# Moving part of the weighted-row products in the preparation phase from VectorE to ScalarE, with the product semaphore split per weight

A Trainium2 kernel in raw Bass, reviewed for correctness before it was run.

## The reference

~~~python
import numpy as np
import jax
import jax.numpy as jnp
def _softmax(x, axis=-1):
    return jax.nn.softmax(x, axis=axis)
def _gelu(x):
    return jax.nn.gelu(x, approximate=True)
def _silu(x):
    return jax.nn.silu(x)
def _sigmoid(x):
    return jax.nn.sigmoid(x)
def _layernorm(x, axis=-1, eps=1e-5):
    m = jnp.mean(x, axis=axis, keepdims=True)
    v = jnp.var(x, axis=axis, keepdims=True)
    return (x - m) / jnp.sqrt(v + eps)
def _scatter_add(tgt, idx, src, axis=0):
    return tgt.at[idx].add(src)
def _segment_sum(src, seg, n):
    return jax.ops.segment_sum(src, seg, n)
kernel_name = 'mk_adj_resnorm_d2_adj_128_f85322'
def setup_inputs(seed: int = 0):
    np.random.seed(seed)
    _w = jnp.asarray
    def _rec_inputs():
        import jax
        import jax.numpy as jnp
        _gk = jax.random.key(seed)
        x = -0.000929 + 1 * jax.random.normal(jax.random.fold_in(_gk, 1), (8192, 128), jnp.float32)
        _a = jax.random.bernoulli(jax.random.fold_in(_gk, 2), 0.00195312, (8192, 8192))
        _a = jnp.logical_or(_a, jnp.swapaxes(_a, -1, -2))
        _a = jnp.logical_or(_a, jnp.eye(8192, dtype=bool))
        _af = _a.astype(jnp.float32)
        adj = _af
        return x, adj
    x, adj = _rec_inputs()
    def _L0_gnn_setup():
        import jax, jax.numpy as jnp
        import numpy as np
        N, EMB, HID = (8192, 128, 128)
        key = jax.random.key(seed)
        k1, k2, k3, k4, k5, k6, k7, k8 = jax.random.split(key, 8)
        inlayer = jax.random.normal(k1, (N, EMB), dtype=jnp.float32)
        inlayer2 = jax.random.normal(k2, (N, 2 * EMB), dtype=jnp.float32)
        adj_mat = jax.random.randint(k3, (N, N), 0, 2).astype(jnp.float32)
        W1 = jax.random.normal(k4, (HID, 2 * EMB), dtype=jnp.float32) / np.sqrt(2 * EMB)
        w2 = jax.random.normal(k5, (HID,), dtype=jnp.float32) / np.sqrt(HID)
        b2 = jax.random.normal(k6, (), dtype=jnp.float32) * 0.01
        w3 = jax.random.normal(k7, (HID,), dtype=jnp.float32) / np.sqrt(HID)
        b3 = jax.random.normal(k8, (), dtype=jnp.float32) * 0.01
        return {'inlayer': inlayer, 'inlayer2': inlayer2, 'adj_mat': adj_mat, 'W1': W1, 'w2': w2, 'b2': b2, 'w3': w3, 'b3': b3}
    _L0_gnn_all = _L0_gnn_setup()
    _L0_gnn_in = {k: v for k, v in _L0_gnn_all.items() if k in ('inlayer2', 'W1', 'w2', 'b2', 'w3', 'b3', )}
    del _L0_gnn_all
    def _L1_gnn_setup():
        import jax, jax.numpy as jnp
        import numpy as np
        N = 8192
        D = 128
        EDGE_P = 0.005
        key = jax.random.key(seed)
        kx, ka, kb = jax.random.split(key, 3)
        x = jax.random.normal(kx, (N, D), dtype=jnp.float32)
        adj = (jax.random.uniform(ka, (N, N)) < EDGE_P).astype(jnp.float32)
        adj = jnp.maximum(adj, jnp.eye(N, dtype=jnp.float32))
        beta = jax.random.uniform(kb, (1,), dtype=jnp.float32)
        return {'x': x, 'adj': adj, 'beta': beta}
    _L1_gnn_all = _L1_gnn_setup()
    _L1_gnn_in = {k: v for k, v in _L1_gnn_all.items() if k in ('beta', )}
    del _L1_gnn_all
    return {
        "x": x,
        "adj": adj,
        "L0_gnn_inlayer2": _L0_gnn_in["inlayer2"],
        "L0_gnn_W1": _L0_gnn_in["W1"],
        "L0_gnn_w2": _L0_gnn_in["w2"],
        "L0_gnn_b2": _L0_gnn_in["b2"],
        "L0_gnn_w3": _L0_gnn_in["w3"],
        "L0_gnn_b3": _L0_gnn_in["b3"],
        "L1_gnn_beta": _L1_gnn_in["beta"],
    }
def reference(x, adj, L0_gnn_inlayer2, L0_gnn_W1, L0_gnn_w2, L0_gnn_b2, L0_gnn_w3, L0_gnn_b3, L1_gnn_beta):
    import jax
    import jax.numpy as jnp
    def _L0_gnn_ref(inlayer, inlayer2, adj_mat, W1, w2, b2, w3, b3):
        import jax, jax.numpy as jnp
        import numpy as np
        N, EMB, HID = (8192, 128, 128)
        in_fts = jnp.einsum('ne,he->nh', inlayer2, W1)
        f1 = in_fts @ w2 + b2
        f2 = in_fts @ w3 + b3
        logits = f1[:, None] + f2[None, :]
        logits = adj_mat * logits
        bias_mat = -1000000000.0 * (1.0 - (adj_mat > 0).astype(jnp.float32))
        coefs = jax.nn.softmax(jax.nn.leaky_relu(logits, 0.01) + bias_mat, axis=1)
        vals = coefs @ inlayer
        return vals
    def _L1_gnn_ref(x, adj, beta):
        import jax, jax.numpy as jnp
        import numpy as np
        N = 8192
        D = 128
        EDGE_P = 0.005
        norm2 = jnp.linalg.norm(x, axis=1, keepdims=True)
        cos = beta[0] * (x @ x.T) / (norm2 @ norm2.T + 1e-07)
        masked = cos + (1.0 - adj) * -1000000000.0
        P = jax.nn.softmax(masked, axis=1)
        return P @ x
    x = _layernorm(x + _L0_gnn_ref(x, L0_gnn_inlayer2, adj, L0_gnn_W1, L0_gnn_w2, L0_gnn_b2, L0_gnn_w3, L0_gnn_b3), axis=-1)
    x = _layernorm(x + _L1_gnn_ref(x, adj, L1_gnn_beta), axis=-1)
    return x
_drawn_inputs = setup_inputs
def setup_inputs(seed=0):
    import zlib
    import numpy as np
    out = dict(_drawn_inputs(seed))
    spreads = {}
    factors = {}
    for name, (base, spread) in spreads.items():
        noise = np.random.default_rng([zlib.crc32(name.encode()), seed]).standard_normal(out[name].shape)
        drawn = base * np.exp(spread * noise) if base else spread * noise
        out[name] = jnp.asarray(drawn.astype(out[name].dtype))
    for name, factor in factors.items():
        out[name] = (out[name] * factor).astype(out[name].dtype)
    return out
~~~

## The kernel before

This version passed the check below.

Parts that the change does not touch are left out, as marked.

~~~python
from contextlib import ExitStack
import numpy as np
import concourse.bass as bass
from concourse import mybir
F32 = mybir.dt.float32
BF16 = mybir.dt.bfloat16
F16 = mybir.dt.float16
U16 = mybir.dt.uint16
U8 = mybir.dt.uint8
ALU = mybir.AluOpType
ACT = mybir.ActivationFunctionType
AX_X = mybir.AxisListType.X
ds = bass.ds
P = 128
N = 8192
D = 128
E2 = 256
JT = N // P
BLK = 512
NB = N // BLK
TB = BLK // P
GJ = 2
NG = JT // GJ
GW = GJ * BLK
CJ = 16
NC = JT // CJ
CG = CJ // GJ
BITS = 16
WPT = P // BITS
WB = BLK // BITS
SJ = 4
NS = JT // SJ
OFF = 2 * NS // NC
XA = D + 1
M0 = 4 * XA
M1 = 264
ONE = 7
HI = 8
LO = HI + D
M1N = M1 - ONE
PC = 8
SLOPE = 0.01
EPS = 1e-5
COS_EPS = 1e-7
BIG = 2.0 ** 100
TINY = 2.0 ** -100
XS = 32.0
MR = 4
AHEAD = 4
E0 = 12
E1 = 6
XR = 3 * D
def wait(eng, sem, value):
    if isinstance(value, int) and value <= 0:
        return
    eng.wait_ge(sem, value)
def build_program(nc, x, adj, in2, w1, w2, b2, w3, b3, beta, ident_d, powers_d, out):
# ... lines 58 to 61 left out
    f1_dram = nc.dram_tensor("f1_scratch", (JT, P), F32, kind="Internal").ap()
    f1_blocks = f1_dram.rearrange("(b t) p -> b (t p)", t=TB)
    xs_dram = nc.dram_tensor("x1_scratch", (N, XR), F32, kind="Internal").ap()
    xs_rows = xs_dram.rearrange("(t p) d -> p t d", p=P)
    with ExitStack() as whole:
        def keep(name, shape, dtype):
            return whole.enter_context(nc.sbuf_tensor(name, shape, dtype))
# ... lines 69 to 75 left out
        f = dict(
# ... lines 77 to 90 left out
            s_open=whole.enter_context(nc.semaphore("s_open0")),
            s_step=whole.enter_context(nc.semaphore("s_step0")),
            s_x=whole.enter_context(nc.semaphore("s_x")),
            s_pow=whole.enter_context(nc.semaphore("s_pow0")),
            s_rn=whole.enter_context(nc.semaphore("s_rn")),
            s_hi=whole.enter_context(nc.semaphore("s_hi0")),
            s_st=whole.enter_context(nc.semaphore("s_st")),
        )
        with ExitStack() as first:
            def sb(name, shape, dtype):
                return first.enter_context(nc.sbuf_tensor(name, shape, dtype))
            t = dict(
# ... lines 103 to 108 left out
                words=first.enter_context(nc.psum_tensor("words", [P, 2, 512], F32)),
                s_adj=[first.enter_context(nc.semaphore(name)) for name in ("s_adj_a", "s_adj_b")],
                s_read=first.enter_context(nc.semaphore("s_read")),
                f1_next=sb("f1_next", [P, BLK], F32),
                s_f1row=first.enter_context(nc.semaphore("s_f1row")),
                s_bits=first.enter_context(nc.semaphore("s_bits")),
# ... lines 115 to 121 left out
def load_adj(nc, sp, t, adj_rows, b, c):
    s = c % 2
    wait(sp, t["s_read"], b * NS + (c - 1))
    sp.dma_start(t["stage"][:, s * TB * SJ * P:(s + 1) * TB * SJ * P].rearrange("p (t c) -> p t c", t=TB),
                 adj_rows[b + c // NS, :, :, c % NS * SJ * P:(c % NS + 1) * SJ * P]).then_inc(t["s_adj"][s], 16)
def pack_load(nc, pe, t, b, q):
    s, chunk = q % 2, q // (NS // NC) % 2
    stage16 = t["stage"][:, :].bitcast(BF16)
    pe.wait_ge(t["s_adj"][s], (b * (NS // 2) + q // 2 + 1) * 16)
    if q % (NS // NC) == 0:
        wait(pe, t["s_bits"], b * NC + q // (NS // NC) - 1)
    for j in range(SJ):
        for i in range(TB):
            at = 2 * (((s * TB + i) * SJ + j) * P)
            col = ((q % (NS // NC)) * SJ + j) * WB + i * WPT
            mm = nc.tensor.matmul(t["words"][:, chunk, col:col + WPT], stage16[:, at + 1:at + 2 * P:2],
                                  t["powers"][:, :], start=True, stop=True, skip_group_check=True)
    mm.then_inc(t["s_read"], 1)
def take_words(nc, act, t, bits, b, c):
    act.wait_ge(t["s_read"], (b * NC + c + 1) * (NS // NC))
    nc.scalar.activation(
        bits[:, ds((b * NC + c) * CJ * WB, CJ * WB)].rearrange("p (j g t) -> p j g t", t=TB, g=WPT),
        t["words"][:, c % 2, :].rearrange("p (j t g) -> p j g t", t=TB, g=WPT), ACT.Copy).then_inc(t["s_bits"], 1)
def prepare(nc, adj_rows, bits, x_rows, in2_rows, w1, w2, b2, w3, b3, beta, ident_d, powers_d, f1_dram, f1_blocks,
            ident16, ones16, mhalf, beta_scale, beta_shift, t, f):
    mov, f2big, alpha, gamma = t["mov"], t["f2big"], t["alpha"], t["gamma"]
    tiny_hi, tiny_lo = t["tiny_hi"], t["tiny_lo"]
    STEPS = JT // PC
    RING = 4
    FV = 5
    PAIRS = [range(0, 2), range(2, PC - FV)]
    with ExitStack() as ctx:
        def sb(name, shape, dtype):
            return ctx.enter_context(nc.sbuf_tensor(name, shape, dtype))
        def sem(name):
            return ctx.enter_context(nc.semaphore(name))
        ident = sb("ident", [P, P], F32)
        powers32 = sb("powers32", [P, WPT], F32)
        ones32 = sb("ones32", [P, P], F32)
        w1_sb = sb("w1_sb", [P, E2], F32)
        w_col = sb("w_col", [P, 2], F32)
        w_rep = sb("w_rep", [P, 2, P], F32)
        row3 = sb("row3", [1, 3], F32)
        v = f["x_blk"][:, :, :].rearrange("p (w h) d -> p w (h d)", w=2)
        cols3 = sb("cols3", [P, 3], F32)
        space = sb("space", [P, max(RING * PC * E2, 6 * PC * XA)], F32)
        in2_ring = space[:, 0:RING * PC * E2].rearrange("p (s j e) -> p s j e", s=RING, j=PC)
        in2_t = [sb(f"in2_t{n}", [P, len(pair) * E2], F32) for n, pair in enumerate(PAIRS)]
        v_cols = sb("v_cols", [P, 2, 2], F32)
        product = f["y"][:, :, :].rearrange("p (w h) d -> p w (h d)", w=2)
        f_step = sb("f_step", [P, 2, FV], F32)
        f1 = sb("f1", [P, JT], F32)
        f2 = sb("f2", [P, JT], F32)
        small = sb("small", [P, JT], F32)
# ... lines 176 to 181 left out
        b_col = sb("b_col", [P, JT], F32)
        d_col = sb("d_col", [P, JT], F32)
        x_early = [sb("x_own", [P, PC * XA], F32)[:, :], f["x1_flat"][:, 0:PC * XA]]
        x_early = [slot.rearrange("p (j d) -> p j d", j=PC) for slot in x_early]
        wx = space[:, 0:4 * PC * XA].rearrange("p (s w j d) -> p s w j d", s=2, w=2, j=PC)
        x_late = space[:, 4 * PC * XA:6 * PC * XA].rearrange("p (s j d) -> p s j d", s=2, j=PC)
        x_ring = x_early + [x_late[:, 0], x_late[:, 1]]
        f1t = sb("f1t", [JT, P], F32)
        tiny32 = sb("tiny32", [1, 2 * XA], F32)
        ps_t = ctx.enter_context(nc.psum_tensor("ps_t", [P, 2, 2 * E2], F32))
        ps_c = ctx.enter_context(nc.psum_tensor("ps_c", [P, 512], F32))
        ps_f = ctx.enter_context(nc.psum_tensor("ps_f", [P, 512], F32))
        ps_m = ctx.enter_context(nc.psum_tensor("ps_m", [P, 512], F32))
        ps_s = ctx.enter_context(nc.psum_tensor("ps_s", [P, 512], F32))
        s_const = sem("s_const")
        s_in2 = [sem(f"s_in2_{s}") for s in range(RING)]
        s_xin = [sem(f"s_xin_{s}") for s in range(RING)]
        s_turn = sem("s_turn0")
        s_tsb = sem("s_tsb")
        s_fpe = sem("s_fpe")
        s_ones = sem("s_ones")
        s_rep = sem("s_rep")
        s_v = sem("s_v")
        s_vsb = sem("s_vsb")
        s_ttr = sem("s_ttr")
        s_f = sem("s_f")
        s_mx = sem("s_mx")
        s_mrow = sem("s_mrow")
        s_chain = sem("s_chain")
        s_exp = sem("s_exp")
        s_f1t = sem("s_f1t")
        s_f1sb = sem("s_f1sb")
        s_f1out = sem("s_f1out")
        s_wx = sem("s_wx")
        s_hi = sem("s_hi")
        s_lo = sem("s_lo")
        s_cs = sem("s_cs")
        s_end = sem("s_end")
        block = ctx.enter_context(nc.Block())
        @block.sync
        def _(sp):
            loads = [(w1_sb[:, :], w1), (ident[:, :], ident_d), (powers32[:, :], powers_d),
                     (w_col[:, 0:1], w2.rearrange("(h o) -> h o", o=1)),
                     (w_col[:, 1:2], w3.rearrange("(h o) -> h o", o=1)),
                     (row3[:, 0:1], b2), (row3[:, 1:2], b3),
                     (row3[:, 2:3], beta.rearrange("(a b) -> a b", a=1))]
            for dst, src in loads:
                sp.dma_start(dst, src).then_inc(s_const, 16)
            sp.wait_ge(s_f, 3)
            for c in range(OFF + 2):
                if c == OFF // 2:
                    sp.wait_ge(s_f1sb, 1)
                    sp.dma_start(f1_dram, f1t[:, :]).then_inc(s_f1out, 16)
                    sp.wait_ge(s_f1out, 16)
                    sp.dma_start(t["f1_next"][:, :], f1_blocks[0:1, :].broadcast_to([P, BLK])).then_inc(t["s_f1row"], 16)
                load_adj(nc, sp, t, adj_rows, 0, c)
        @block.tensor
        def _(pe):
# ... lines 240 to 250 left out
            def use_turned(k, pair):
                pe.wait_ge(s_tsb, 2 * k + pair + 1)
                for i, tile in enumerate(PAIRS[pair]):
                    col = 2 * (k * (PC - FV) + tile)
                    for h in range(2):
                        mm = nc.tensor.matmul(ps_f[:, col:col + 2], in2_t[pair][:, (2 * i + h) * P:(2 * i + h + 1) * P],
                                              v_cols[:, h, :], start=(h == 0), stop=(h == 1), skip_group_check=True)
                mm.then_inc(s_fpe, 1)
            for k in range(STEPS):
                pe.wait_ge(s_in2[k % RING], (k // RING + 1) * 16)
                for pair in range(2):
                    wait(pe, s_tsb, 2 * (k - 1) + pair + 1)
                    for i, tile in enumerate(PAIRS[pair]):
                        for h in range(2):
                            mm = nc.tensor.transpose(
                                ps_t[:, pair, (2 * i + h) * P:(2 * i + h + 1) * P],
                                in2_ring[:, k % RING, FV + tile, h * P:(h + 1) * P], ident[:, :])
                    mm.then_inc(s_turn, 1)
                    if k:
                        use_turned(k - 1, pair)
                if k in (4, 5, 6):
                    pack_load(nc, pe, t, 0, k - 4)
            for pair in range(2):
                use_turned(STEPS - 1, pair)
            pe.wait_ge(s_mx, 1)
            nc.tensor.transpose(ps_m[0:1, 0:P], mx[:, :], ident[:, :]).then_inc(s_mrow, 1)
            pe.wait_ge(s_mx, 2)
            nc.tensor.matmul(ps_m[:, P:P + 1], ones32[0:1, :], mx_one[:, :], start=True, stop=True,
                             skip_group_check=True).then_inc(s_mrow, 1)
            pe.wait_ge(s_chain, 3)
            nc.tensor.transpose(ps_m[0:JT, 2 * P:3 * P], f1[:, :], ident[:, :]).then_inc(s_f1t, 1)
            load = 3
            for k in range(STEPS):
                pe.wait_ge(s_xin[k % RING], (k // RING + 1) * 16)
                pe.wait_ge(s_wx, k * 2 + 2)
                for j in range(PC):
                    mm = nc.tensor.matmul(ps_s[0:1, 0:XA], ones32[:, 0:1], x_ring[k % RING][:, j, :],
                                          start=False, stop=False, skip_group_check=True)
                mm.then_inc(s_cs, 1)
                if load < OFF:
                    pack_load(nc, pe, t, 0, load)
                    load += 1
        @block.gpsimd
        def _(pool):
            nc.gpsimd.memset(mhalf[:, :], -0.5)
            for k in range(STEPS):
                if k >= RING:
                    pool.wait_ge(s_f, k - RING + 3)
                    pool.wait_ge(s_turn, 2 * (k - RING) + 2)
                if k == 0:
                    pool.wait_ge(s_const, 16 * 8)
                pool.dma_start(in2_ring[:, k % RING, :, :], in2_rows[:, k * PC:(k + 1) * PC, :])\
                    .then_inc(s_in2[k % RING], 16)
            for k in range(STEPS):
                if k == 2:
                    pool.wait_ge(s_f, STEPS + 2)
                    pool.wait_ge(s_turn, 2 * STEPS)
                wait(pool, s_cs, k - RING + 1)
                pool.dma_start(x_ring[k % RING][:, :, 0:D], x_rows[:, k * PC:(k + 1) * PC, :]).then_inc(s_xin[k % RING], 16)
        @block.scalar
        def _(act):
            act.wait_ge(s_v, 1)
            nc.scalar.activation(v[:, :, :], ps_t[:, 0, :].rearrange("p (w e) -> p w e", w=2), ACT.Copy)
            nc.scalar.activation(v_cols[:, :, :], ps_c[:, 4:8].rearrange("p (h w) -> p h w", h=2), ACT.Copy)
            nc.scalar.activation(cols3[:, :], ps_c[:, 0:3], ACT.Copy).then_inc(s_vsb, 1)
            for k in range(STEPS):
                for pair in range(2):
                    act.wait_ge(s_turn, 2 * k + pair + 1)
                    wait(act, s_fpe, 2 * (k - 1) + pair + 1)
                    width = len(PAIRS[pair]) * E2
                    nc.scalar.activation(in2_t[pair][:, :], ps_t[:, pair, 0:width], ACT.Copy).then_inc(s_tsb, 1)
            act.wait_ge(s_chain, 1)
            nc.scalar.activation(b_col[:, :], f2[:, :], ACT.Exp)
            nc.scalar.activation(d_col[:, :], f2[:, :], ACT.Exp, scale=SLOPE).then_inc(s_exp, 1)
            act.wait_ge(s_chain, 7)
            nc.scalar.activation(alpha[:, :], za[:, :], ACT.Exp)
            nc.scalar.activation(gamma[:, :], zg[:, :], ACT.Exp).then_inc(s_exp, 1)
            act.wait_ge(s_vsb, 1)
            nc.scalar.activation(beta_scale[:, :], cols3[:, 2:3], ACT.Copy, scale=1.0 / (XS * XS))
            for k in range(STEPS):
                if k == 3:
                    take_words(nc, act, t, bits, 0, 0)
                for w in range(2):
                    act.wait_ge(s_wx, k * 2 + w + 1)
                    nc.scalar.activation(mov[:, ds(k * PC, PC), 2 * w * XA:(2 * w + 1) * XA],
                                         wx[:, k % 2, w, :, :], ACT.Copy).then_inc(s_hi, 1)
        @block.vector
        def _(dve):
            links = [0]
            def chain(instruction):
                links[0] += 1
                instruction.then_inc(s_chain, 1)
                dve.wait_ge(s_chain, links[0])
            nc.vector.memset(ones16[:, :], 1.0)
            for slot in x_early:
                nc.vector.memset(slot[:, :, D:XA], 1.0)
            nc.vector.memset(ps_s[:, :], 0.0).then_inc(s_ones, 1)
            nc.vector.memset(tiny32[:, :], 0.0).then_inc(s_ones, 1)
            nc.vector.memset(ones32[:, :], 1.0).then_inc(s_ones, 1)
            dve.wait_ge(s_ones, 3)
            nc.vector.memset(small[:, 0:1], 0.0).then_inc(s_f, 2)
            dve.wait_ge(s_const, 16 * 8)
            nc.vector.tensor_copy(ident16[:, :], ident[:, :])
            nc.vector.tensor_copy(t["powers"][:, :], powers32[:, :])
            for w in range(2):
                nc.vector.tensor_scalar(w_rep[:, w, :], ones32[:, :], w_col[:, w:w + 1], None, ALU.mult).then_inc(s_rep, 1)
            dve.wait_ge(s_vsb, 1)
            with dve.Fori(0, STEPS // RING) as n:
                for s in range(RING):
                    k = n * RING + s
                    dve.wait_ge(s_in2[s], n * 16 + 16)
                    for j in range(FV):
                        for w in range(2):
# ... lines 364 to 368 left out
                            nc.vector.tensor_tensor_reduce(
                                product[:, w, :], in2_ring[:, s, j, :], v[:, w, :], 1.0, 0.0, ALU.mult, ALU.add,
                                f_step[:, w, j:j + 1]).then_inc(s_ttr, 1)
                    dve.wait_ge(s_ttr, (k + 1) * 2 * FV)
                    nc.vector.tensor_copy(f1[:, ds(k * PC, FV)], f_step[:, 0, :])
                    nc.vector.tensor_copy(f2[:, ds(k * PC, FV)], f_step[:, 1, :]).then_inc(s_f, 1)
            dve.wait_ge(s_fpe, 2 * STEPS)
            shares = ps_f[:, 0:2 * (PC - FV) * STEPS].rearrange("p (k j w) -> p w k j", w=2, k=STEPS)
            nc.vector.memset(x_late[:, :, :, D:XA], 1.0)
            for w, f in enumerate((f1, f2)):
                nc.vector.tensor_copy(f[:, :].rearrange("p (k j) -> p k j", k=STEPS)[:, :, FV:PC],
                                      shares[:, w, :, :]).then_inc(s_f, 1)
            dve.wait_ge(s_f, STEPS + 4)
            nc.vector.reduce_max(mx[:, :], f2[:, :], AX_X).then_inc(s_mx, 1)
            dve.wait_ge(s_mrow, 1)
            nc.vector.reduce_max(mx_one[:, :], ps_m[0:1, 0:P], AX_X).then_inc(s_mx, 1)
            dve.wait_ge(s_mrow, 2)
            nc.vector.tensor_copy(mx_all[:, :], ps_m[:, P:P + 1]).then_inc(s_mx, 1)
            dve.wait_ge(s_mx, 3)
            chain(nc.vector.tensor_scalar(f2[:, :], f2[:, :], mx_all[:, 0:1], None, ALU.subtract))
            chain(nc.vector.tensor_scalar(f1[:, :], f1[:, :], cols3[:, 0:1], cols3[:, 1:2], ALU.add, ALU.add))
            chain(nc.vector.tensor_scalar(f1[:, :], f1[:, :], mx_all[:, 0:1], None, ALU.add))
            chain(nc.vector.tensor_scalar(small[:, :], f1[:, :], SLOPE, None, ALU.mult))
            chain(nc.vector.tensor_tensor(row_max[:, :], f1[:, :], small[:, :], ALU.max))
            chain(nc.vector.tensor_tensor(za[:, :], f1[:, :], row_max[:, :], ALU.subtract))
            chain(nc.vector.tensor_tensor(zg[:, :], small[:, :], row_max[:, :], ALU.subtract))
            chain(nc.vector.tensor_scalar(f2big[:, :], f2[:, :], BIG, None, ALU.mult))
            chain(nc.vector.tensor_scalar(beta_shift[:, :], cols3[:, 2:3], -1.0, None, ALU.mult))
            chain(nc.vector.tensor_tensor(beta_shift[:, :], beta_shift[:, :], cols3[:, 2:3], ALU.min))
            dve.wait_ge(s_f1t, 1)
            nc.vector.tensor_copy(f1t[:, :], ps_m[0:JT, 2 * P:3 * P]).then_inc(s_f1sb, 1)
            dve.wait_ge(s_exp, 1)
            def products(k):
                dve.wait_ge(s_xin[k % RING], (k // RING + 1) * 16)
                wait(dve, s_lo, 2 * (k - 1))
                for w, factor in enumerate((b_col, d_col)):
                    nc.vector.tensor_tensor(
                        wx[:, k % 2, w, :, :], x_ring[k % RING],
                        factor[:, k * PC:(k + 1) * PC].unsqueeze(2).to_broadcast([P, PC, XA]), ALU.mult).then_inc(s_wx, 1)
            def low_parts(k):
                for w in range(2):
                    dve.wait_ge(s_hi, k * 2 + w + 1)
                    nc.vector.tensor_tensor(
                        mov[:, k * PC:(k + 1) * PC, (2 * w + 1) * XA:(2 * w + 2) * XA], wx[:, k % 2, w, :, :],
                        mov[:, k * PC:(k + 1) * PC, 2 * w * XA:(2 * w + 1) * XA], ALU.subtract).then_inc(s_lo, 1)
            products(0)
            for k in range(1, STEPS):
                products(k)
                low_parts(k - 1)
            low_parts(STEPS - 1)
            dve.wait_ge(s_cs, STEPS)
            chain(nc.vector.tensor_scalar(tiny32[:, XA:2 * XA], ps_s[0:1, 0:XA], TINY, None, ALU.mult))
            chain(nc.vector.tensor_copy(tiny_hi[:, :], tiny32[:, :]))
            nc.vector.tensor_tensor(tiny_lo[:, :], tiny32[:, :], tiny_hi[:, :], ALU.subtract).then_inc(s_end, 1)
def norm_rows(nc, dve, s_step, done, rows, stats, mv, ve):
    def statistics():
        dve.wait_ge(s_step, done)
        for i in range(TB):
            ins = nc.vector.bn_stats(stats[:, i, :], rows[:, i, :])
        ins.then_inc(s_step, 1)
    def moments():
        dve.wait_ge(s_step, done + 1)
        nc.vector.memset(ve[:, :], 0.0)
        for i in range(TB):
            ins = nc.vector.bn_aggr(mv[:, i, :], stats[:, i, :])
        ins.then_inc(s_step, 1)
    def variance():
        dve.wait_ge(s_step, done + 2)
        nc.vector.tensor_scalar(ve[:, :], mv[:, :, 1], EPS, None, ALU.add).then_inc(s_step, 1)
    return statistics, moments, variance
def x1_steps(nc, dve, f, b):
# ... lines 440 to 447 left out
    def residual():
        dve.wait_ge(s_step, base + 1)
        dve.wait_ge(s_x, (b + 1) * 16)
        for i in range(TB):
            ins = nc.vector.scalar_tensor_tensor(
                out=y[:, i, :], in0=sums[:, i, 0:D], scalar=inv[:, i:i + 1], in1=x_blk[:, i, :],
                op0=ALU.mult, op1=ALU.add)
        ins.then_inc(s_step, 1)
    statistics, moments, variance = norm_rows(nc, dve, s_step, base + 2, y, stats, mv, ve)
    def scale_rows():
        dve.wait_ge(s_pow, b + 1)
        dve.wait_ge(s_st, b * 16 + 16)
        for i in range(TB):
            ins = nc.vector.tensor_scalar(x1[:, i, :], y[:, i, :], mv[:, i, 0:1], rstd[:, i:i + 1],
                                          ALU.subtract, ALU.mult)
        ins.then_inc(s_step, 1)
    def norm_a():
        nc.vector.tensor_tensor(n2[:, :], rstd[:, :], rstd[:, :], ALU.mult).then_inc(s_step, 1)
    def norm_b():
        dve.wait_ge(s_step, base + 7)
        nc.vector.tensor_tensor(n2[:, :], n2[:, :], mv[:, :, 1], ALU.mult).then_inc(s_step, 1)
    def norm_c():
        dve.wait_ge(s_step, base + 8)
        nc.vector.tensor_scalar(n2[:, :], n2[:, :], float(D), COS_EPS, ALU.mult, ALU.add)\
            .then_inc(s_step, 1)
    def normed_rows():
        dve.wait_ge(s_rn, b + 1)
        for i in range(TB):
            ins = nc.vector.tensor_scalar(y[:, i, :], x1[:, i, :], rnorm[:, i:i + 1], XS,
                                          ALU.mult, ALU.mult)
        ins.then_inc(s_step, 1)
    def x1_low():
        dve.wait_ge(s_hi, b * 2 + 1)
# ... lines 481 to 488 left out
def x1_high(nc, act, f, b):
    act.wait_ge(f["s_step"], b * E0 + 6)
    nc.scalar.activation(f["x1_out"][:, :, 2 * D:3 * D], f["x1"], ACT.Copy).then_inc(f["s_hi"], 1)
def xn_high(nc, act, f, b):
    act.wait_ge(f["s_step"], b * E0 + 10)
    nc.scalar.activation(f["x1_out"][:, :, 4 * D:5 * D], f["y"][:, :, :], ACT.Copy).then_inc(f["s_hi"], 1)
def row_powers(nc, pool, f, mhalf, b):
    pool.wait_ge(f["s_step"], b * E0 + 5)
# ... lines 497 to 504 left out
def layer0(nc, adj_rows, x_rows, f1_blocks, bits, ones16, mhalf, xs_rows, t, f):
# ... lines 506 to 510 left out
    with ExitStack() as ctx:
        def sb(name, shape, dtype):
            return ctx.enter_context(nc.sbuf_tensor(name, shape, dtype))
        def sem(name):
            return ctx.enter_context(nc.semaphore(name))
# ... lines 516 to 522 left out
        acc = ctx.enter_context(nc.psum_tensor("acc0", [P, TB, 512], F32))
# ... lines 524 to 534 left out
        def _(sp):
            def load_f1(b):
                wait(sp, s_f1use, b)
                sp.dma_start(f1_next[:, :], f1_blocks[ds(b, 1), :].broadcast_to([P, BLK])).then_inc(s_f1row, 16)
            def load_x(b):
                wait(sp, s_step, (b - 1) * E0 + 2)
                sp.dma_start(x_blk[:, :, :], x_rows[:, ds(b * TB, TB), :]).then_inc(s_x, 16)
            for c in range(OFF + 2, OFF + NS):
# ... lines 543 to 560 left out
        def _(pe):
            def block_sums(b, packs):
                for g in range(NG):
                    pe.wait_ge(s_lower, b * NG + g + 1)
                    for i in range(TB):
# ... lines 566 to 570 left out
                        for j in range(GJ):
                            for w, weights in enumerate((upper, lower)):
                                for half in range(2):
                                    at = (2 * w + half) * XA
                                    mm = nc.tensor.matmul(
# ... lines 576 to 578 left out
                                        start=False, stop=False, skip_group_check=True)
                        if g == NG - 1 and i < TB - 1:
                            mm.then_inc(s_tile, 1)
                    mm.then_inc(s_used, 1)
                    if g % 2 == 1 and g // 2 < packs:
                        pack_load(nc, pe, t, b, OFF + g // 2)
            with pe.Fori(0, NB - 1) as b:
# ... lines 586 to 588 left out
        def _(act):
            def finish_part(b):
                act.wait_ge(s_open, (b + 1) * TB)
                for i in range(TB):
                    if i < TB - 1:
                        act.wait_ge(s_tile, b * (TB - 1) + i + 1)
                    else:
                        act.wait_ge(s_used, (b + 1) * NG)
                    nc.scalar.activation(part[:, i, :], acc[:, i, XA:2 * XA], ACT.Copy,
                                         scale=gamma[:, ds(b * TB + i, 1)]).then_inc(s_part, 1)
            def block_sides(b, finish, chunks):
                act.wait_ge(s_f1row, (b + 1) * 16)
                wait(act, s_side, b * NG)
                nc.scalar.activation(f1_row[:, :], f1_next[:, :], ACT.Copy).then_inc(s_f1use, 1)
                act.wait_ge(s_f1use, b + 1)
                for g in range(NG):
                    wait(act, s_upper, b * NG + g - 1)
                    for j in range(GJ):
                        jt = g * GJ + j
                        ins = nc.scalar.activation(side[:, g % 2, j * BLK:(j + 1) * BLK], f1_row[:, :], ACT.Relu,
                                                   bias=f2big[:, jt:jt + 1], scale=BIG)
                    ins.then_inc(s_side, 1)
                    if g % CG == CG - 1 and g // CG + 1 < chunks:
                        take_words(nc, act, t, bits, b, g // CG + 1)
                    if finish:
# ... lines 614 to 629 left out
        def _(dve):
            def spread(b, c):
                wait(dve, s_lower, b * NG + c * CG)
                dve.wait_ge(s_bits, b * NC + c + 1)
                source = chunk_words(bits, b, c)
                target = mask[:, :].rearrange("p (j k w) -> p j k w", k=BITS, w=WB)
                for k in range(BITS):
                    shift, op = (14 - k, ALU.logical_shift_left) if k < 15 else (1, ALU.logical_shift_right)
                    ins = nc.vector.tensor_scalar(target[:, :, k, :], source, shift, 0x4000, op, ALU.bitwise_and)
                ins.then_inc(s_mask, 1)
            def make_upper(b, g):
                m = (g % CG) * GW
                dve.wait_ge(s_side, b * NG + g + 1)
                if g % CG == 0:
                    dve.wait_ge(s_mask, b * NC + g // CG + 1)
                wait(dve, s_used, b * NG + g + 1 - MR)
                nc.vector.tensor_tensor(upper[:, g % MR, :, :].rearrange("p j i -> p (j i)"), side[:, g % 2, :],
                                        mask16[:, m:m + GW], ALU.min).then_inc(s_upper, 1)
# ... lines 648 to 653 left out
            def gather_sums(b):
                for i in range(TB):
                    dve.wait_ge(s_part, b * TB + i + 1)
                    nc.vector.scalar_tensor_tensor(
                        out=sums[:, i, :], in0=acc[:, i, 0:XA], scalar=alpha[:, ds(b * TB + i, 1)],
                        in1=part[:, i, :], op0=ALU.mult, op1=ALU.add).then_inc(s_open, 1)
            def finish(b):
                at = (2, 5, 10, 11, 12, 14, 18, 19, 20, 22, 23, 27)
# ... lines 662 to 679 left out
def layer1(nc, xs_rows, out_rows, bits, ident16, ones16, mhalf, beta_scale, beta_shift, f):
    TT = 4
    TL = 2 * TT
    LS = 4
    with ExitStack() as ctx:
        def sb(name, shape, dtype):
            return ctx.enter_context(nc.sbuf_tensor(name, shape, dtype))
        def sem(name):
            return ctx.enter_context(nc.semaphore(name))
# ... lines 689 to 708 left out
        acc = ctx.enter_context(nc.psum_tensor("acc1", [P, TB, 512], F32))
        scores = ctx.enter_context(nc.psum_tensor("scores", [P, 2, GJ, BLK], F32))
# ... lines 711 to 740 left out
        def _(sp):
            for k in range(JT // TL):
                if k == JT // TL - 1:
                    sp.wait_ge(f["s_st"], 16 * (NB + 1))
                wait(sp, s_turn, 2 * (k - LS + 1))
                at = k % LS * TL
                sp.dma_start(xn_rows[:, at:at + TL, :], xs_rows[:, k * TL:(k + 1) * TL, 2 * D:3 * D])\
# ... lines 748 to 752 left out
            def load_x1(b):
                wait(sp, s_step, (b - 1) * E1 + 2)
                sp.dma_start(x1_blk[:, :].rearrange("p (t d) -> p t d", t=TB), xs_rows[:, ds(b * TB, TB), 0:D]).then_inc(s_x, 16)
            def store(b):
# ... lines 757 to 765 left out
        def _(pe):
            pe.wait_ge(s_one, 1)
            for k in range(JT // TT):
                load = k // 2
                if k % 2 == 0:
                    pe.wait_ge(s_xn[load % LS], (load // LS + 1) * 16)
                wait(pe, s_thi, k - 1)
                wait(pe, s_tlo, k - 1)
                for half in range(2):
                    for i in range(TT):
# ... lines 776 to 787 left out
            def make_scores(b, g, slot, n):
                wait(pe, s_exps, n - 1)
                for j in range(GJ):
                    for m, (left, right) in enumerate(((0, 0), (0, 1), (1, 0))):
# ... lines 792 to 833 left out
        def _(act):
            for k in range(JT // TT):
# ... lines 836 to 840 left out
                nc.scalar.activation(xnt[:, 0, k * TT * P:(k + 1) * TT * P], scores[:, k % 2, 0, :],
                                     ACT.Copy).then_inc(s_thi, 1)
            def make_exps(b, g):
                act.wait_ge(s_scores, b * NG + g + 1)
                wait(act, s_wts, b * NG + g - 1)
                nc.scalar.activation(exps[:, g % 2, :], scores[:, g % 2, :, :].rearrange("p j i -> p (j i)"), ACT.Exp,
                                     bias=beta_shift[:, 0:1], scale=beta_scale[:, 0:1]).then_inc(s_exps, 1)
            def finish_part(b):
                act.wait_ge(s_open, (b + 1) * TB)
                for i in range(TB):
                    if i < TB - 1:
                        act.wait_ge(s_tile, b * (TB - 1) + i + 1)
                    else:
                        act.wait_ge(s_used, (b + 1) * NG)
                    nc.scalar.activation(part[:, i, 1:XA], acc[:, i, XA:M1N], ACT.Copy).then_inc(s_part, 1)
            def finish_norm(b):
                act.wait_ge(s_step, (b + 1) * E1)
                act.wait_ge(s_st, b * 16 + 16)
                for i in range(TB):
                    nc.scalar.activation(result[:, i, :], y[:, i, :], ACT.Identity, bias=shift[:, i:i + 1],
                                         scale=rstd[:, i:i + 1]).then_inc(s_norm, 1)
            def block_exps(b, finish):
                for g in range(NG):
# ... lines 864 to 880 left out
        def _(dve):
# ... lines 882 to 892 left out
            dve.wait_ge(s_cs, 1)
            nc.vector.tensor_scalar(tiny32[:, :], acc[0:1, 0, 0:M1N], TINY, None, ALU.mult).then_inc(s_cs, 1)
            dve.wait_ge(s_cs, 2)
            nc.vector.tensor_copy(tiny_hi[:, :], tiny32[:, :]).then_inc(s_cs, 1)
            dve.wait_ge(s_cs, 3)
            nc.vector.tensor_tensor(tiny_lo[:, :], tiny32[:, :], tiny_hi[:, :], ALU.subtract).then_inc(s_tiny, 1)
            def spread(b, c):
                wait(dve, s_wts, b * NG + c * CG)
                source = chunk_words(bits, b, c)
                target = mask[:, :].rearrange("p (j k w) -> p j k w", k=BITS // 2, w=WB)
                for k in range(BITS // 2):
                    ins = nc.vector.tensor_scalar(target[:, :, k, :], source, k, 0x0101,
                                                  ALU.logical_shift_right, ALU.bitwise_and)
                ins.then_inc(s_mask, 1)
            def make_weights(b, g):
                m = (g % CG) * GW
                at = (g % MR) * GW
                dve.wait_ge(s_exps, b * NG + g + 1)
                if g % CG == 0:
                    dve.wait_ge(s_mask, b * NC + g // CG + 1)
                wait(dve, s_used, b * NG + g + 1 - MR)
                rows = "p (j h r) -> p j h r"
                nc.vector.tensor_tensor(wts[:, at:at + GW].rearrange(rows, j=GJ, h=2),
                                        exps[:, g % 2, :].rearrange(rows, j=GJ, h=2),
                                        mask8[:, m:m + GW].rearrange("p (j r h) -> p j h r", j=GJ, h=2),
                                        ALU.mult).then_inc(s_wts, 1)
            def make_low(b, g):
                at = (g % MR) * GW
# ... lines 921 to 923 left out
            def finish(b):
# ... lines 925 to 933 left out
                def residual():
# ... lines 935 to 937 left out
                    for i in range(TB):
                        ins = nc.vector.scalar_tensor_tensor(
                            out=y[:, i, :], in0=sums[:, i, 1:XA], scalar=inv[:, i:i + 1],
                            in1=x1_blk[:, i * D:(i + 1) * D], op0=ALU.mult, op1=ALU.add)
                    ins.then_inc(s_step, 1)
                statistics, moments, variance = norm_rows(nc, dve, s_step, base + 2, y, stats, mv, ve)
                def less_mean():
                    dve.wait_ge(s_pow, b + 1)
                    nc.vector.scalar_tensor_tensor(
                        out=shift[:, :], in0=mv[:, :, 0], scalar=-1.0, in1=rstd[:, :],
                        op0=ALU.mult, op1=ALU.mult).then_inc(s_step, 1)
                return {1: gather_sums, 2: invert, 4: residual, 6: statistics, 10: moments, 11: variance,
                        13: less_mean}
# ... lines 951 to 966 left out
def kernel(**inputs):
# ... lines 968 to 979 left out
    def dram(name):
        a = arrays[name]
        return nc.dram_tensor(name, a.shape, mybir.dt.from_np(a.dtype), kind="ExternalInput").ap()
    aps = [dram("in_" + name) for name in names]
    out = nc.dram_tensor("out", (N, D), F32, kind="ExternalOutput").ap()
# ... lines 985 to 988 left out
~~~

## The change

The preparation phase multiplies each group of eight x tiles by two per-row factors, `b_col` and `d_col`, before the products are split into high and low parts. The change takes load off VectorE by having ScalarE compute the `d_col` products for the steps in `ACT_DX`, as eight `ACT.Copy` activations with a per-partition scale. `s_wx` becomes a pair of semaphores, one per factor, so that the high-part copies and the column-sum matmuls wait for each product by step number.

~~~diff
--- before.py
+++ after.py
@@ -147,8 +147,9 @@
     mov, f2big, alpha, gamma = t["mov"], t["f2big"], t["alpha"], t["gamma"]
     tiny_hi, tiny_lo = t["tiny_hi"], t["tiny_lo"]
     STEPS = JT // PC
     RING = 4
+    ACT_DX = (1, 2, 3, 5, 6)
     FV = 5
     PAIRS = [range(0, 2), range(2, PC - FV)]
     with ExitStack() as ctx:
         def sb(name, shape, dtype):
@@ -211,9 +212,9 @@
         s_exp = sem("s_exp")
         s_f1t = sem("s_f1t")
         s_f1sb = sem("s_f1sb")
         s_f1out = sem("s_f1out")
-        s_wx = sem("s_wx")
+        s_wx = [sem("s_bx"), sem("s_dx")]
         s_hi = sem("s_hi")
         s_lo = sem("s_lo")
         s_cs = sem("s_cs")
         s_end = sem("s_end")
@@ -281,9 +282,10 @@
             nc.tensor.transpose(ps_m[0:JT, 2 * P:3 * P], f1[:, :], ident[:, :]).then_inc(s_f1t, 1)
             load = 3
             for k in range(STEPS):
                 pe.wait_ge(s_xin[k % RING], (k // RING + 1) * 16)
-                pe.wait_ge(s_wx, k * 2 + 2)
+                for w in range(2):
+                    pe.wait_ge(s_wx[w], k + 1)
                 for j in range(PC):
                     mm = nc.tensor.matmul(ps_s[0:1, 0:XA], ones32[:, 0:1], x_ring[k % RING][:, j, :],
                                           start=False, stop=False, skip_group_check=True)
                 mm.then_inc(s_cs, 1)
@@ -324,15 +326,23 @@
             nc.scalar.activation(d_col[:, :], f2[:, :], ACT.Exp, scale=SLOPE).then_inc(s_exp, 1)
             act.wait_ge(s_chain, 7)
             nc.scalar.activation(alpha[:, :], za[:, :], ACT.Exp)
             nc.scalar.activation(gamma[:, :], zg[:, :], ACT.Exp).then_inc(s_exp, 1)
+            act.wait_ge(s_exp, 1)
             act.wait_ge(s_vsb, 1)
             nc.scalar.activation(beta_scale[:, :], cols3[:, 2:3], ACT.Copy, scale=1.0 / (XS * XS))
             for k in range(STEPS):
                 if k == 3:
                     take_words(nc, act, t, bits, 0, 0)
+                if k in ACT_DX:
+                    act.wait_ge(s_xin[k % RING], (k // RING + 1) * 16)
+                    wait(act, s_lo, 2 * (k - 1))
+                    for j in range(PC):
+                        ins = nc.scalar.activation(wx[:, k % 2, 1, j, :], x_ring[k % RING][:, j, :], ACT.Copy,
+                                                   scale=d_col[:, k * PC + j:k * PC + j + 1])
+                    ins.then_inc(s_wx[1], 1)
                 for w in range(2):
-                    act.wait_ge(s_wx, k * 2 + w + 1)
+                    act.wait_ge(s_wx[w], k + 1)
                     nc.scalar.activation(mov[:, ds(k * PC, PC), 2 * w * XA:(2 * w + 1) * XA],
                                          wx[:, k % 2, w, :, :], ACT.Copy).then_inc(s_hi, 1)
         @block.vector
         def _(dve):
@@ -401,11 +411,13 @@
             def products(k):
                 dve.wait_ge(s_xin[k % RING], (k // RING + 1) * 16)
                 wait(dve, s_lo, 2 * (k - 1))
                 for w, factor in enumerate((b_col, d_col)):
+                    if w == 1 and k in ACT_DX:
+                        continue
                     nc.vector.tensor_tensor(
                         wx[:, k % 2, w, :, :], x_ring[k % RING],
-                        factor[:, k * PC:(k + 1) * PC].unsqueeze(2).to_broadcast([P, PC, XA]), ALU.mult).then_inc(s_wx, 1)
+                        factor[:, k * PC:(k + 1) * PC].unsqueeze(2).to_broadcast([P, PC, XA]), ALU.mult).then_inc(s_wx[w], 1)
             def low_parts(k):
                 for w in range(2):
                     dve.wait_ge(s_hi, k * 2 + w + 1)
                     nc.vector.tensor_tensor(
~~~

## The check

The check is the build for the chip, then a run in the instruction-level simulator with its race detector on. The run must end, and the outputs must be finite and agree with the reference within bounds. The ways it can end:

A. it passes
B. a data race: two accesses to the same memory (SBUF, PSUM or DRAM) that nothing orders, a PSUM bank conflict among them
C. a semaphore race: a wait that different increments can meet, or an increment or clear that is not ordered with a wait and can change what the wait sees
D. deadlock or hang: instructions wait on each other for ever, whether the build finds the cycle, the simulator stops, or the run times out
E. NaN or inf turns up in an output or on the way
F. wrong values: finite, but they differ from the reference by more than the check allows
G. a read of memory that was never written or still holds another tile's data, or an access out of bounds
H. the build refuses the kernel: no space, an operand or instruction that the hardware rules do not allow, or a check of the builder such as low-precision accumulation
I. the chip stops the program with an error

## The review, before the run

Sizes: `STEPS` = 8, `RING` = 4, `XA` = 129. VectorE makes the d product for k = 0, 4, 7 and ScalarE makes it for k = 1, 2, 3, 5, 6.

**Totals.** `s_wx[0]` gets 8 increments, all from VectorE. `s_wx[1]` gets 3 from VectorE and 5 from ScalarE. The largest wait on either is 8, so the counts close.

**Order of the increments on `s_wx[1]`.** This place deserves the least trust, because two engines raise one counter and the waits identify a step by count alone.
- VectorE 0 before ScalarE 1: ScalarE waits `s_wx[1]` >= 1 in step 0. Ordered.
- ScalarE 3 against VectorE 4: `products(4)` runs before `low_parts(3)`. It waits for `s_xin[0]` >= 32 and, through `wait(dve, s_lo, 2 * (k - 1))`, for `s_lo` >= 6.
 - `s_lo` = 6 needs `low_parts(2)`, which needs `s_hi` >= 6, the end of ScalarE's step 2.
 - The reload behind `s_xin[0]` needs only `s_cs` >= 1.
 - Nothing here covers ScalarE's d product of step 3, so the two increments are unordered.
- ScalarE 6 against VectorE 7: `s_lo` >= 12 reaches only to `s_hi` >= 12, which is step 5. Also unordered.

After step 2 the counter is 3. The wait for 4 in step 3, on ScalarE (`act.wait_ge(s_wx[w], k + 1)`) and on TensorE, can be met by VectorE's step-4 increment instead of ScalarE's own. The wait for 7 has the same ambiguity.

If the wrong increment arrives first, two things lose protection:
- ScalarE may copy `wx[:, 1, 1]` before its own eight writes have landed. The Trainium skill ("VectorE: DVE Perf Modes") reports stale same-engine reads without a semaphore, including for a ScalarE accumulator output used as the next op's scale.
- TensorE may raise `s_cs` to 4, which lets GpSimd reload `x_ring[3]` while ScalarE still reads it.

**Likely timing.** Using the Trainium skill ("ScalarE: Activation LUTs"), each 129-element activation with a scale pointer costs about 0.39 us and overlaps by 0.09 us, so eight take about 2.4 us. `take_words` adds about 0.6 us in step 3. After `s_hi` = 6, VectorE has one low part and two products of 1032 fp32 elements, about 1.2 us each, or 3.7 us. The intended order probably occurs with under 1 us to spare, so values are probably right. A detector that looks for ambiguous waits does not depend on that margin.

**Checked and found safe**
- Reuse of `wx[:, k % 2, 1]` by ScalarE: `wait(act, s_lo, 2 * (k - 1))` covers the low parts of step k - 2, which themselves follow the high copies.
- `space` overlap: `wx` lies over `in2_ring`. ScalarE has passed `s_turn` = 16 and `s_chain` >= 7, so the transposes and VectorE reductions on the ring are finished.
- Ones column of `x_ring`: the memsets precede the chain that ScalarE waits on, so it is initialised.
- `d_col` as scale: the new `act.wait_ge(s_exp, 1)` orders ScalarE's own write before the read.
- Reloads of slots 0, 1 and 2: the waits for 1, 2 and 3 cannot be met by VectorE 4, which needs ScalarE's step 2 finished.
- Deadlock: ScalarE step k needs `low_parts(k-2)`, which needs ScalarE step k - 2. `take_words` needs `s_read` = 4, reached after TensorE's step 0. No cycle.
- Operands: `ACT.Copy` with a `[P, 1]` scale is already used in `finish_part`. Shapes are `[P, XA]` on both sides.
- Numerics: the same fp32 product is formed, ones column included.

Splitting by factor separates b from d but leaves d with two unsynchronised producers. One counter per producer, or a VectorE wait for ScalarE's step k - 1 before steps 4 and 7, would close it.

Chances: A 0.09, B 0.09, C 0.77, D 0.01, E 0.005, F 0.015, G 0.01, H 0.01, I 0.00.

Forecast: C

## The result

The version failed with a semaphore race.

~~~text
SemaphoreRace: Activation (I-599) waits for semaphore $138 s_dx >= 4, which can be met by Activation (I-595) (incremented it to 4) and also by DVE (I-943) (incremented it to 5): on hardware the wait may pass after either.
~~~

## The repair

A later version passed the same check. Against the failing version:

~~~diff
--- before.py
+++ after.py
@@ -207,24 +207,31 @@
         s_ttr = sem("s_ttr")
         s_f = sem("s_f")
         s_mx = sem("s_mx")
         s_mrow = sem("s_mrow")
         s_chain = sem("s_chain")
         s_exp = sem("s_exp")
         s_f1t = sem("s_f1t")
         s_f1sb = sem("s_f1sb")
         s_f1out = sem("s_f1out")
-        s_wx = [sem("s_bx"), sem("s_dx")]
+        s_bx = sem("s_bx")
+        s_dx = sem("s_dx")
+        s_dx_act = sem("s_dx_act")
         s_hi = sem("s_hi")
         s_lo = sem("s_lo")
         s_cs = sem("s_cs")
         s_end = sem("s_end")
         block = ctx.enter_context(nc.Block())
+        def product_sem(k, w):
+            if w == 0:
+                return s_bx, k + 1
+            by_act = sum(n in ACT_DX for n in range(k + 1))
+            return (s_dx_act, by_act) if k in ACT_DX else (s_dx, k + 1 - by_act)
         @block.sync
         def _(sp):
             loads = [(w1_sb[:, :], w1), (ident[:, :], ident_d), (powers32[:, :], powers_d),
                      (w_col[:, 0:1], w2.rearrange("(h o) -> h o", o=1)),
                      (w_col[:, 1:2], w3.rearrange("(h o) -> h o", o=1)),
                      (row3[:, 0:1], b2), (row3[:, 1:2], b3),
                      (row3[:, 2:3], beta.rearrange("(a b) -> a b", a=1))]
             for dst, src in loads:
                 sp.dma_start(dst, src).then_inc(s_const, 16)
@@ -278,19 +285,19 @@
             pe.wait_ge(s_mx, 2)
             nc.tensor.matmul(ps_m[:, P:P + 1], ones32[0:1, :], mx_one[:, :], start=True, stop=True,
                              skip_group_check=True).then_inc(s_mrow, 1)
             pe.wait_ge(s_chain, 3)
             nc.tensor.transpose(ps_m[0:JT, 2 * P:3 * P], f1[:, :], ident[:, :]).then_inc(s_f1t, 1)
             load = 3
             for k in range(STEPS):
                 pe.wait_ge(s_xin[k % RING], (k // RING + 1) * 16)
                 for w in range(2):
-                    pe.wait_ge(s_wx[w], k + 1)
+                    pe.wait_ge(*product_sem(k, w))
                 for j in range(PC):
                     mm = nc.tensor.matmul(ps_s[0:1, 0:XA], ones32[:, 0:1], x_ring[k % RING][:, j, :],
                                           start=False, stop=False, skip_group_check=True)
                 mm.then_inc(s_cs, 1)
                 if load < OFF:
                     pack_load(nc, pe, t, 0, load)
                     load += 1
         @block.gpsimd
         def _(pool):
@@ -333,21 +340,21 @@
             for k in range(STEPS):
                 if k == 3:
                     take_words(nc, act, t, bits, 0, 0)
                 if k in ACT_DX:
                     act.wait_ge(s_xin[k % RING], (k // RING + 1) * 16)
                     wait(act, s_lo, 2 * (k - 1))
                     for j in range(PC):
                         ins = nc.scalar.activation(wx[:, k % 2, 1, j, :], x_ring[k % RING][:, j, :], ACT.Copy,
                                                    scale=d_col[:, k * PC + j:k * PC + j + 1])
-                    ins.then_inc(s_wx[1], 1)
+                    ins.then_inc(s_dx_act, 1)
                 for w in range(2):
-                    act.wait_ge(s_wx[w], k + 1)
+                    act.wait_ge(*product_sem(k, w))
                     nc.scalar.activation(mov[:, ds(k * PC, PC), 2 * w * XA:(2 * w + 1) * XA],
                                          wx[:, k % 2, w, :, :], ACT.Copy).then_inc(s_hi, 1)
         @block.vector
         def _(dve):
             links = [0]
             def chain(instruction):
                 links[0] += 1
                 instruction.then_inc(s_chain, 1)
                 dve.wait_ge(s_chain, links[0])
@@ -410,19 +417,19 @@
             dve.wait_ge(s_exp, 1)
             def products(k):
                 dve.wait_ge(s_xin[k % RING], (k // RING + 1) * 16)
                 wait(dve, s_lo, 2 * (k - 1))
                 for w, factor in enumerate((b_col, d_col)):
                     if w == 1 and k in ACT_DX:
                         continue
                     nc.vector.tensor_tensor(
                         wx[:, k % 2, w, :, :], x_ring[k % RING],
-                        factor[:, k * PC:(k + 1) * PC].unsqueeze(2).to_broadcast([P, PC, XA]), ALU.mult).then_inc(s_wx[w], 1)
+                        factor[:, k * PC:(k + 1) * PC].unsqueeze(2).to_broadcast([P, PC, XA]), ALU.mult).then_inc(product_sem(k, w)[0], 1)
             def low_parts(k):
                 for w in range(2):
                     dve.wait_ge(s_hi, k * 2 + w + 1)
                     nc.vector.tensor_tensor(
                         mov[:, k * PC:(k + 1) * PC, (2 * w + 1) * XA:(2 * w + 2) * XA], wx[:, k % 2, w, :, :],
                         mov[:, k * PC:(k + 1) * PC, 2 * w * XA:(2 * w + 1) * XA], ALU.subtract).then_inc(s_lo, 1)
             products(0)
             for k in range(1, STEPS):
                 products(k)
~~~

## Why

The fault is one counter with two producers. VectorE raises `s_wx[1]` (printed as `s_dx`) for steps 0, 4 and 7 with `.then_inc(s_wx[w], 1)`. ScalarE raises the same semaphore for steps 1, 2, 3, 5 and 6 with `ins.then_inc(s_wx[1], 1)`. Both readers name a step only by a total: `act.wait_ge(s_wx[w], k + 1)` and `pe.wait_ge(s_wx[w], k + 1)`. That total identifies a step only if the eight increments come in step order.

The first three do. VectorE's step 0 precedes ScalarE's step 1, because ScalarE waits for `s_dx` >= 1 in its own step 0. ScalarE's steps 1 and 2 follow in its program order. VectorE's step 4 cannot be earlier than those, because `products(4)` runs `wait(dve, s_lo, 2 * (k - 1))`, a wait for 6. The sixth `s_lo` increment comes from `low_parts(2)`, which needs `s_hi` >= 6, the end of ScalarE's step 2.

From there nothing orders the next two. VectorE calls `products(4)` before `low_parts(3)`, so its next d product needs nothing from ScalarE's step 3. ScalarE meanwhile runs `take_words` and the eight activations of step 3. The count stands at 3, and either engine may raise it to 4.

The tool reports this case. A wait for `s_dx` >= 4 on ScalarE is `k + 1` with k = 3. In the simulated order ScalarE's increment came first, to 4, and VectorE's came second, to 5. As no dependency fixes that order, the tool says the wait "can be met by" either. The message therefore does not depend on the values having gone wrong in the run.

The repair gives each producer its own counter. `ins.then_inc(s_dx_act, 1)` belongs to ScalarE alone, and VectorE raises `product_sem(k, w)[0]`, which is `s_dx` for its own d steps. The thresholds count only that producer's steps:

- ScalarE steps 1, 2, 3, 5, 6 wait for `s_dx_act` >= 1, 2, 3, 4, 5.
- VectorE steps 0, 4, 7 wait for `s_dx` >= 1, 2, 3.

Each counter now rises in one engine's program order, so a value stands for exactly one step. Both waits, on TensorE and on ScalarE, use `product_sem(k, w)`, so both are changed. This cures the ambiguity: each wait now requires the product of its own step. It does not merely hide it.

Renaming `s_wx[0]` to `s_bx` has no part in the cure. That semaphore always had VectorE as its only producer. The earlier passing kernel had one semaphore for both factors and was unambiguous for the same reason.

The evidence leaves some things open. The same reasoning makes the wait for 7 ambiguous (ScalarE step 6 against VectorE step 7), but the tool printed a finding for the wait for 4 alone. The message also does not say whether the TensorE wait for 4 would have been reported as well. Whether VectorE's increment ever wins in practice was not run.

## On a chip

It could do harm on a chip if VectorE's step-4 increment arrived first: TensorE's wait for 4 would pass early, `s_cs` would reach 4, and GpSimd could reload `x_ring[3]` while ScalarE still reads it for the step-3 d product. This rests on the waits in the code; the simulator saw the intended order, and nothing shown says how often the other order would occur on a chip.

## The review in hindsight

The review was right. The deciding step was following `wait(dve, s_lo, 2 * (k - 1))` for k = 4 back to "`s_hi` >= 6, the end of ScalarE's step 2" and finding that nothing covered ScalarE's step 3. It then named the wait for 4 and both engines that can meet it, as the tool did.

One of its two consequences is less certain than the other, though the lost wait it points to is real. It says "ScalarE may copy `wx[:, 1, 1]` before its own eight writes have landed". In the loop `for w in range(2):` the w = 0 high copy, a 1032-element activation, stands between the last d product and the d copy. The skill page it cites found, for VectorE, that one intervening operation removed the stale read; for ScalarE's ordinary outputs it shows nothing either way. The early reload of `x_ring[3]` is the firmer harm. This does not touch the forecast.

## What to carry to other kernels

When work is moved from one engine to another, list every engine that increments each semaphore. If two engines raise one counter, prove for each wait that names less than the total that the increments are ordered so that only one set of them can meet it; a correct total and a correct simulated order do not replace that proof. Where the order cannot be proved, give each producing compute engine its own counter and compute the threshold from that producer's own steps, as the passing repair does. This does not carry over to DMAs: two DMAs in flight that share one semaphore can fill each other's count even when one engine issues both.
